# A change to a kernel

A Trainium2 kernel in raw Bass. Each change is traced through the code before it is run; then its result is given, and at the end why.

## The inputs

From the reference program:

~~~python
kernel_name = 'mk_vit_tower_d4_tok_img256_r4_88068c'
~~~

The reference program's inputs, by name, type and shape:

~~~text
x: float32 [128, 64, 64, 1]
L0_tok_p_w: float32 [32, 3]
L0_tok_p_b: float32 [32]
L0_tok_fw: float32 [4, 2, 32, 32, 12, 12, 2]
L0_tok_w1_w: float32 [4, 32, 32]
L0_tok_w1_b: float32 [4, 32]
L0_tok_w2_w: float32 [4, 32, 32]
L0_tok_w2_b: float32 [4, 32]
L0_tok_q1_w: float32 [4, 32]
L0_tok_q1_b: float32 [4]
L0_tok_q2_w: float32 [1, 4]
L0_tok_q2_b: float32 [1]
L0_attn_q_weight: float32 [64, 64]
L0_ffn_gate_w: float32 [64, 8]
L0_ffn_gate_b: float32 [8]
L0_ffn_w1: float32 [8, 64, 256]
L0_ffn_b1: float32 [8, 256]
L0_ffn_w2: float32 [8, 256, 64]
L0_ffn_b2: float32 [8, 64]
L1_attn_wqv_w: float32 [1536, 64]
L1_attn_wqv_b: float32 [1536]
L1_attn_wk: float32 [8, 64]
L1_attn_fanin_w: float32 [64, 64]
L1_attn_fanin_b: float32 [64]
L1_ffn_router_w: float32 [8, 64]
L1_ffn_w1: float32 [8, 64, 64]
L1_ffn_b1: float32 [8, 64]
L1_ffn_w2: float32 [8, 64, 64]
L1_ffn_b2: float32 [8, 64]
L2_attn_Wqkv: float32 [192, 64]
L2_attn_ln1_g: float32 [64]
L2_attn_ln1_b: float32 [64]
L2_attn_W1: float32 [64, 64]
L2_attn_b1: float32 [64]
L2_attn_W2: float32 [64, 64]
L2_attn_b2: float32 [64]
L2_attn_ln2_g: float32 [64]
L2_attn_ln2_b: float32 [64]
L2_ffn_Wr: float32 [64, 8]
L2_ffn_br: float32 [8]
L2_ffn_W1: float32 [8, 64, 128]
L2_ffn_b1: float32 [8, 128]
L2_ffn_W2: float32 [8, 128, 64]
L2_ffn_b2: float32 [8, 64]
L2_ffn_gamma: float32 [64]
L2_ffn_beta: float32 [64]
L3_attn_w_norm1: float32 [64]
L3_attn_w_qkv: float32 [64, 192]
L3_attn_w_out: float32 [64, 64]
L3_attn_b_out: float32 [64]
L3_attn_w_norm2: float32 [64]
L3_ffn_W_gat: float32 [64, 16]
L3_ffn_att_src: float32 [4, 4]
L3_ffn_att_dst: float32 [4, 4]
L3_ffn_b_gat: float32 [16]
L3_ffn_ln_gamma: float32 [16]
L3_ffn_ln_beta: float32 [16]
L3_ffn_W1: float32 [4, 64, 128]
L3_ffn_b1: float32 [4, 128]
L3_ffn_W2: float32 [4, 128, 64]
L3_ffn_b2: float32 [4, 64]
L3_ffn_edge_index: int32 [2, 262144]
~~~

## The kernel

This version passes the check below. Parts that the changes do not touch are left out, as marked.

~~~python
import itertools
import numpy as np
from contextlib import ExitStack, contextmanager
import concourse.bass as bass
from concourse import mybir
F32 = mybir.dt.float32
I32 = mybir.dt.int32
BF16 = mybir.dt.bfloat16
F16 = mybir.dt.float16
ALU = mybir.AluOpType
ACT = mybir.ActivationFunctionType
AX = mybir.AxisListType.X
P = 128
# ... lines 14 to 31 left out
        self.ident, self.ones, self.upto, self.before, self.iota = c["ident"], c["ones"], c["upto"], c["before"], c["iota"]
# ... lines 33 to 118 left out
    sp = np.zeros((4, KQ, KYG, KX, 2, GI))
# ... lines 120 to 842 left out
def pick_first_of(c, v, t, val, key, pick, tmp, e):
# ... lines 844 to 846 left out
    c.link(v.tensor_tensor(pick, val, bc(key, e), ALU.is_equal))
    c.link(v.tensor_tensor(pick, pick, order, ALU.mult))
    c.link(v.tensor_reduce(tmp, pick, AX, ALU.max))
    c.link(v.tensor_tensor(pick, pick, bc(tmp, e), ALU.is_equal))
# ... lines 851 to 1012 left out
def experts(t, name, make_gate, E, F, act_fn, w1, b1, w2, b2, pick, base, finish, gain=None, shift=None, beside=None, late=None):
# ... lines 1014 to 1019 left out
    with ExitStack() as ctx:
# ... lines 1021 to 1038 left out
        with t.stage(*names, *gate_sems, "f_loaded", "row_placed", "row_out", "pool_first0", "pool_first1") as (block, own, centred, squared, var_ready, std_ready, x_ready, xt_turned, xt_moved, l_done, each_ready,
# ... lines 1040 to 1063 left out
            def _(pe):
# ... lines 1065 to 1093 left out
                def spreads(p):
# ... lines 1095 to 1097 left out
                    if shared == 1:
                        for j in range(2):
# ... lines 1100 to 1102 left out
                            pe.matmul(g_bank[j][:, :], pick[half, 2 * v + j, :], gate_t[half, g % 2, :], start=True, stop=True).then_inc(g_spread, 1)
                    else:
                        if p >= 2:
                            pe.wait_ge(gated, 2 * (p - 1))
                        pe.matmul(g_bank[p % 2][:, :], pick[0:4 * E, v, :], gate_t[0:4 * E, g % 2, :], start=True, stop=True).then_inc(g_spread, 1)
# ... lines 1108 to 2176 left out
NODES = NB * S
EDGES = 262144
LISTED = EDGES + NODES
COLS = LISTED // P
RUN = 64
CHUNKS_E = LISTED // (P * RUN)
ROWS = LISTED // RUN
HD, EX = 4, 4
# ... lines 2185 to 2187 left out
PICKS = 7
TURNED = PICKS * PICK_COLS
ASKED = RUN - TURNED
# ... lines 2191 to 2348 left out
def graph_table(t, d, start, wg, att_src, att_dst, el, keep, flag, far, first, begin, tab):
    nc = t.nc
    CK = TILES // IT
    BANKS = -(-CHUNKS_E // 4)
    with ExitStack() as ctx:
# ... lines 2354 to 2357 left out
        bits = sb("bits", [P, CHUNKS_E, TURNED], I32)
        near = sb("near", [P, CHUNKS_E, TURNED])
        near_t = sb("near_t", [TURNED, CHUNKS_E * P], F16)
# ... lines 2361 to 2366 left out
        with t.stage(*names) as (block, asked, where_in, starts_kept, loaded, own, near_ready, near_turned, near_moved, near_kept, centred, squared, var_ready, std_ready,
# ... lines 2368 to 2385 left out
            def _(pe):
                def turn_near(b):
                    if b >= 2:
                        pe.wait_ge(near_moved, b - 1)
                    for c in range(4 * b, min(4 * b + 4, CHUNKS_E)):
# ... lines 2391 to 2415 left out
            def _(act):
                def move_near(b):
                    width = (min(4 * b + 4, CHUNKS_E) - 4 * b) * P
# ... lines 2419 to 2435 left out
            def _(v):
# ... lines 2437 to 2440 left out
                    c.link(v.tensor_tensor(prod[:], wg, a[0:D], ALU.mult))
                    c.link(v.tensor_reduce(tab_w[:, 16 + HD * n:16 + HD * (n + 1)], prod[:].rearrange("p (h e) -> p h e", e=EX), AX, ALU.add))
                v.wait_ge(loaded, 32)
                sources = el[:, 1:COLS + 1, 0].rearrange("p (c j) -> p c j", j=RUN)[:, :, ASKED:RUN]
                c.link(v.tensor_scalar(bits[:], sources, NEAR * P - 1, None, ALU.bitwise_and))
                v.tensor_copy(near[:], bits[:]).then_inc(near_ready, 1)
                v.wait_ge(near_ready, 1)
                def norm(i):
                    hi, xi = t.h[:, i * IT:(i + 1) * IT, :], x[:, i % 2]
                    c.link(v.tensor_reduce(mean, hi, AX, ALU.add))
                    c.link(v.tensor_scalar(mean, mean, -1.0 / D, None, ALU.mult))
                    if i >= 2:
                        v.wait_ge(xt_turned, G * (i - 1))
                    v.tensor_tensor(xi, hi, bc(mean, D), ALU.add).then_inc(centred, 1)
                    v.wait_ge(squared, i + 1)
                    c.link(v.tensor_reduce(var, t.n_tmp[:], AX, ALU.add))
                    v.tensor_scalar(var, var, 1.0 / D, 1e-5, ALU.mult, ALU.add).then_inc(var_ready, 1)
                    v.wait_ge(std_ready, i + 1)
                    c.link(v.reciprocal(mean, var))
                    v.tensor_tensor(xi, xi, bc(mean, D), ALU.mult).then_inc(x_ready, 1)
                    v.wait_ge(x_ready, i + 1)
                for i in range(CK):
                    norm(i)
                    if i == 0:
                        c.link(v.tensor_copy(nodef[:], el[:, :, 1]))
                        c.link(v.tensor_scalar(begin[:], nodef[:, 1:2], float(NODES - 1), None, ALU.min))
                        c.link(v.tensor_copy(first[:], begin[:]))
                    if i == 1:
                        c.link(v.tensor_tensor(keep[:], nodef[:, 1:COLS + 1], nodef[:, 0:COLS], ALU.is_equal))
                        c.link(v.tensor_scalar(flag[:], keep[:], -1.0, 1.0, ALU.mult, ALU.add))
                    if i == 2:
                        c.link(v.tensor_scalar(bits[:], sources, 9, None, ALU.logical_shift_right))
                        c.link(v.tensor_copy(far[:], bits[:]))
def graph_attention(t, d, start, wg, att_src, att_dst, b_gat, gamma, beta, scores):
    nc = t.nc
    NEG = -1e30
    with ExitStack() as outer:
        tail3 = t.sb("g_tail3", [P, 3, 20], ctx=outer)
        sb = lambda name, shape, dt=F32: t.sb("g_" + name, shape, dt, ctx=outer)
        el = sb("el", [P, COLS + 1, 2], I32)
        keep = sb("keep", [P, COLS])
        flag = sb("flag", [P, COLS])
        far = sb("far", [P, CHUNKS_E, TURNED])
        first = sb("first", [P, 1], I32)
        begin = sb("begin", [P, 1])
        tab = sb("tab", [P, TILES, TB])
        graph_table(t, d, start, wg, att_src, att_dst, el, keep, flag, far, first, begin, tab)
        with ExitStack() as ctx:
            GB, LR, HB, LEAD = 3, 6, 3, 2
            TURNS = CHUNKS_E * PICKS
            WIDE = PICK_COLS * P
            sb = lambda name, shape, dt=F32: t.sb("g_" + name, shape, dt, ctx=ctx)
            g = sb("g", [P, GB, RUN, TB])
            g0 = sb("g0", [P, TB])
            fence = sb("fence", [P, RUN])
            own_score = sb("own_score", [P, 2, HD, RUN])
            e = sb("e", [P, HD, RUN])
            a = sb("a", [P, HD, RUN])
            m = sb("m", [P, 2, HD, RUN + 1])
            r = sb("r", [P, HD, RUN])
            vals = sb("vals", [P, HD, EX, RUN])
            st = sb("st", [P, 2, RUN, HD, EX + 2])
            near = sb("near", [P, LR, WIDE], F16)
            hot = sb("hot", [P, HB, NEAR, WIDE], BF16)
            apart = sb("apart", [P, 2, WIDE], F16)
            parts = sb("parts", [P, NEAR, 3, HD * EX, FAR], BF16)
            left = sb("left", [P, NEAR, FAR, HD * EX])
            mask = sb("mask", [P, TURNED, FAR])
            prod = sb("prod", [P, PICK_COLS, HD * EX, FAR])
            part = sb("part", [P, TURNED, HD * EX])
            names = ["own", "em", "ee_ready", "st_ready", "even_kept", "odd_kept", "hot_near", "hot_far", "apart_done", "picked_out", "chosen", "table_split", "pool_first0", "pool_row0", "pool_row1", "pool_row2"]
            names += [f"near_in{n}" for n in range(LR)]
            with t.stage(*names) as (block, own, em, ee_ready, st_ready, even_sent, odd_sent, hot_v, hot_a, apart_done, picked, chosen, table_split, first_in, *rest):
                gathered, near_in = rest[0:GB], rest[GB:]
                state_sent = (even_sent, odd_sent)
                @block.sync
                def _(sp):
                    def near_to(lo, hi):
                        for n in range(lo, hi):
                            if n >= LR:
# ... lines 2521 to 2532 stand in the diff
                def _(p):
                    p.indirect_dma_start(out=g0[:], out_offset=None, in_=d["table"], in_offset=bass.IndirectOffsetOnAxis(ap=first[:, 0:1], axis=0)).then_inc(first_in, 16)
                    for c in range(CHUNKS_E):
                        if c >= GB:
                            p.wait_ge(st_ready, c - GB + 1)
                        for j in range(ASKED):
                            at = c * RUN + j + 1
                            p.indirect_dma_start(out=g[:, c % GB, j, :], out_offset=None, in_=d["table"], in_offset=bass.IndirectOffsetOnAxis(ap=el[:, at, 0:1], axis=0)).then_inc(gathered[c % GB], 16)
                    p.wait_ge(first_in, 16)
                    for k in range(GB):
                        p.wait_ge(gathered[k], 16 * ASKED * len(range(k, CHUNKS_E, GB)))
                @block.tensor
                def _(pe):
                    pe.wait_ge(table_split, 1)
                    for n in range(TURNS):
                        pe.wait_ge(hot_v, n + 1)
                        pe.wait_ge(hot_a, n + 1)
                        if n >= 4:
                            pe.wait_ge(chosen, n - 3)
                        for j in range(PICK_COLS):
                            out = t.bank[n % 4 * 2 + j // 2][:, j % 2 * 256:j % 2 * 256 + 256]
                            for k in range(NEAR):
                                for s in range(3):
                                    last = pe.matmul(out, hot[:, n % HB, k, j * P:(j + 1) * P], parts[:, k, s].rearrange("p f i -> p (f i)"), start=(k == 0 and s == 0), stop=(k == NEAR - 1 and s == 2))
                        last.then_inc(picked, 1)
                @block.scalar
                def _(act):
                    def hot_far(n):
                        act.wait_ge(near_in[n % LR], 16 * (n // LR + 1))
                        if n >= HB:
                            act.wait_ge(picked, n - HB + 1)
                        if n >= 1:
                            act.wait_ge(hot_a, n)
                        for k in range(2):
                            last = act.activation(apart[:, k], near[:, n % LR, :], ACT.Abs, bias=t.place[:, NEAR + 2 + k:NEAR + 3 + k])
                        last.then_inc(apart_done, 1)
                        act.wait_ge(apart_done, n + 1)
# ... lines 2570 to 2575 stand in the diff
                        if c >= 0:
# ... lines 2577 to 2584 stand in the diff
                    iota_far = t.iota[:, 0:FAR].unsqueeze(1).broadcast_to([P, TURNED, FAR])
                    def hot_near(n):
                        if n < TURNS:
                            v.wait_ge(near_in[n % LR], 16 * (n // LR + 1))
                            if n >= HB:
                                v.wait_ge(picked, n - HB + 1)
                            for k in range(2):
                                last = v.tensor_scalar(hot[:, n % HB, k, :], near[:, n % LR, :], t.place[:, k:k + 1], None, ALU.is_equal)
                            last.then_inc(hot_v, 1)
                    def mask_of(c):
                        q.link(v.tensor_tensor(mask[:], bc(far[:, c, :], FAR), iota_far, ALU.is_equal))
                    def choose(c, i):
                        n = PICKS * c + i
                        hot_near(n + LEAD)
                        v.wait_ge(picked, n + 1)
                        for b in range(2):
                            j = 2 * b
                            got = t.bank[n % 4 * 2 + b][:, :].rearrange("p (j f i) -> p j f i", j=2, f=HD * EX)
                            of = mask[:, PICK_COLS * i + j:PICK_COLS * i + j + 2, :].unsqueeze(2).broadcast_to([P, 2, HD * EX, FAR])
                            last = v.tensor_tensor(prod[:, j:j + 2], got, of, ALU.mult)
                        last.then_inc(chosen, 1)
                        v.wait_ge(chosen, n + 1)
                        at = ASKED + PICK_COLS * i
                        q.link(v.tensor_reduce(g[:, c % GB, at:at + PICK_COLS, 0:HD * EX], prod[:], AX, ALU.add))
                    def own_scores(c):
                        gp = g[:, c % GB, ASKED:RUN, :]
                        for k, w in enumerate((att_src, att_dst)):
                            q.link(v.tensor_tensor(part[:], gp[:, :, 0:HD * EX], w.unsqueeze(1).broadcast_to([P, TURNED, HD * EX]), ALU.mult))
                            q.link(v.tensor_reduce(gp[:, :, 16 + HD * k:16 + HD * (k + 1)], part[:].rearrange("p j (h e) -> p j h e", e=EX), AX, ALU.add))
                    t3 = tail3[:].rearrange("p a (h f) -> p a h f", f=EX + 1)
                    by_near = tab[:].rearrange("p (i n) f -> p n i f", n=NEAR)
                    for s in range(3):
                        for k in range(NEAR):
                            part_of = parts[:, k, s].rearrange("p f i -> p i f")
                            whole = by_near[:, k, :, 0:HD * EX] if s == 0 else left[:, k]
                            last = v.tensor_copy(part_of, whole)
                        q.link(last)
                        if s < 2:
                            for k in range(NEAR):
                                part_of = parts[:, k, s].rearrange("p f i -> p i f")
                                whole = by_near[:, k, :, 0:HD * EX] if s == 0 else left[:, k]
                                last = v.tensor_tensor(left[:, k], whole, part_of, ALU.subtract)
                            q.link(last)
                    v.sem_inc(table_split, 1)
                    for n in range(LEAD):
                        hot_near(n)
                    mask_of(0)
                    for i in range(PICKS):
                        choose(0, i)
                    own_scores(0)
                    for c in range(CHUNKS_E):
                        k, was = c % 2, 1 - c % 2
# ... lines 2637 to 2642 stand in the diff
                        v.wait_ge(gathered[c % GB], 16 * ASKED * (c // GB + 1))
                        q.link(v.tensor_tensor(a[:], gn[:, :, 20:24].rearrange("p j h -> p h j"), each(flag), ALU.mult))
                        for h in range(HD):
                            before = g0[:, 20 + h:21 + h] if c == 0 else own_score[:, was, h, RUN - 1:RUN]
                            last = v.tensor_tensor_scan(own_k[:, h, :], keep[:, now], a[:, h, :], before, ALU.mult, ALU.add)
# ... lines 2648 to 2653 stand in the diff
                        q.link(last)
                        q.link(v.tensor_copy(mk[:, :, 0:1], mk[:, :, 1:2] if c == 0 else m[:, was, :, RUN:RUN + 1]))
# ... lines 2656 to 2673 stand in the diff
                                last = v.tensor_tensor_scan(sk[:, :, h, f], r[:, h, :], new, before, ALU.mult, ALU.add)
# ... lines 2675 to 2683 stand in the diff
                    q.link(v.tensor_reduce(begin[:], flag[:], AX, ALU.max))
                    q.link(v.tensor_copy(tail3[:, 2, :], begin[:].broadcast_to([P, 20])))
        with ExitStack() as ctx:
            sb = lambda name, shape, dt=F32: t.sb("k_" + name, shape, dt, ctx=ctx)
            HALF = NODES // 2
            line = sb("line", [20, 3, P])
            mm = sb("mm", [20, P + 1])
            ww = sb("ww", [20, P])
            back = sb("back", [20, 2, P + 1])
            co = sb("co", [P, ST + 1])
            low = sb("low", [P, 3])
            x0 = sb("x0", [P, HALF], I32)
            x1 = sb("x1", [P, HALF], I32)
            pick = sb("pick", [P, NODES])
            end = sb("end", [P, TILES], I32)
            rowf = sb("rowf", [P, TILES])
            se = sb("se", [P, TILES, HD, EX + 2])
            sc_all = sb("sc", [P, TILES, ST + 1])
            mx = sb("mx", [P, TILES, HD])
            wa = sb("wa", [P, TILES, HD])
            wb = sb("wb", [P, TILES, HD])
            agg = sb("agg", [P, TILES, HD, EX])
            tmp = sb("tmp", [P, TILES, HD, EX])
            s1 = sb("s1", [P, TILES])
            s2 = sb("s2", [P, TILES])
            sc = sc_all[:, :, 0:ST].rearrange("p k (h f) -> p k h f", f=EX + 2)
            carry4 = co[:, 0:ST].rearrange("p (h f) -> p h f", f=EX + 2)
            with t.stage("f_loaded", "own", "staged", "pool_gathered", "turned", "add_done", "ex_done", "r_ready", "turn_done", "picked", "x_ready", "a_ready", "s_done", "s_moved", "diffs", "exped", "var_ready", "std_ready") as \
                    (block, loaded, own, staged, gathered, line_turned, row_diffs, row_exped, back_ready, back_turned, picked, floated, co_ready, sc_done, sc_moved, diffs, exped, var_ready, std_ready):
                @block.sync
                def _(sp):
                    for half in range(2):
                        if half:
                            sp.wait_ge(picked, 1)
                        for dst, off in ((x0, 0), (x1, 1)):
                            lo = half * HALF + off
                            sp.dma_start(dst[:], d["starts"][lo:lo + HALF].unsqueeze(0).broadcast_to([P, HALF])).then_inc(loaded, 16)
                    sp.wait_ge(loaded, 64)
                @block.gpsimd
                def _(p):
                    p.wait_ge(staged, 1)
                    for k in range(TILES):
                        p.indirect_dma_start(out=se[:, k].rearrange("p h f -> p (h f)"), out_offset=None, in_=d["states"], in_offset=bass.IndirectOffsetOnAxis(ap=end[:, k:k + 1], axis=0)).then_inc(gathered, 16)
                    p.wait_ge(gathered, 16 * TILES)
                @block.tensor
                def _(pe):
                    for k in range(3):
                        last = pe.transpose(t.bank[0][0:20, k * P:(k + 1) * P], tail3[:, k, :], t.ident[:, :])
                    last.then_inc(line_turned, 1)
                    pe.wait_ge(back_ready, 1)
                    for k in range(2):
                        last = pe.transpose(t.bank[1][:, k * 20:(k + 1) * 20], back[:, k, 0:P], t.ident[0:20, 0:20])
                    last.then_inc(back_turned, 1)
                    pe.wait_ge(co_ready, 1)
                    for b in range(4):
                        if b % 2 == 0:
                            pe.wait_ge(picked, b // 2 + 1)
                        for j in range(16):
                            k = b * 16 + j
                            last = pe.matmul(t.bank[2 + b][:, j * (ST + 1):(j + 1) * (ST + 1)], pick[:, k * P:(k + 1) * P], co[:], start=True, stop=True)
                        last.then_inc(sc_done, 1)
                @block.scalar
                def _(act):
                    act.wait_ge(row_diffs, 1)
                    act.activation(ww[:], ww[:], ACT.Exp).then_inc(row_exped, 1)
                    act.activation(line[:, 1, :], line[:, 1, :], ACT.Exp).then_inc(row_exped, 1)
                    for half in range(2):
                        act.wait_ge(loaded, 32 * (half + 1))
                        for x in (x0, x1):
                            act.activation(x[:].bitcast(F32), x[:], ACT.Copy).then_inc(floated, 1)
                    for b in range(4):
                        act.wait_ge(sc_done, b + 1)
                        act.activation(sc_all[:, 16 * b:16 * b + 16, :].rearrange("p k f -> p (k f)"), t.bank[2 + b][:, 0:16 * (ST + 1)], ACT.Copy).then_inc(sc_moved, 1)
                    act.wait_ge(diffs, 1)
                    act.activation(wa[:], wa[:], ACT.Exp).then_inc(exped, 1)
                    act.activation(wb[:], wb[:], ACT.Exp).then_inc(exped, 1)
                    act.wait_ge(var_ready, 1)
                    act.activation(s2[:], s2[:], ACT.Sqrt).then_inc(std_ready, 1)
                @block.vector
                def _(v):
# ... lines 2764 to 2792 left out
                    for half in range(2):
                        v.wait_ge(floated, 2 * (half + 1))
                        part = pick[:, half * HALF:(half + 1) * HALF]
# ... lines 2796 to 2873 left out
def tower_layout(inp):
# ... lines 2875 to 2887 left out
    for k, v in (("pick", one), ("pick_pairs", two), ("pick_four", one[0:4, 0:4])):
# ... lines 2889 to 2939 left out
def vit_tower(nc, const, fno_in, weights, edges, out):
    with ExitStack() as ctx:
# ... lines 2942 to 2947 left out
        for name, shape, dt in (("listed", [P, COLS, 2], I32), ("sorted1", [LISTED, 2], I32), ("sorted2", [LISTED + 1, 2], I32),
                                ("place1", [LISTED], I32), ("place2", [LISTED, 1], I32), ("starts", [NODES + 1], I32),
                                ("table", [NODES, TB], F32), ("states", [LISTED, ST], F32), ("carries", [ROWS + 1, ST], F32),
                                ("near", [CHUNKS_E * TURNED * P], F16)):
# ... lines 2952 to 2968 left out
        with ExitStack() as sending:
            by_row = Scatter(t, sending, "by_row", ranks.pos, ranks.by_column, d["sorted2"])
            experts(t, "e0", lambda ctx: TopOneGate(t, ctx, w["e0_gate"][:], w["e0_gate_b"][:]), 8, 256, ACT.Relu, w["e0_w1"], w["e0_b1"], w["e0_w2"], w["e0_b2"], w["pick"], None, "guard",
# ... lines 2972 to 2977 left out
            experts(t, "e2", lambda ctx: ImageGate(t, ctx, w["e2_gate"][:]), 8, 128, ACT.Gelu, w["e2_w1"], w["e2_b1"], w["e2_w2"], w["e2_b2"], w["pick"], "own", "norm", w["e2_gamma"][:], w["e2_beta"][:],
# ... lines 2979 to 3009 left out
~~~

## The check

Each version is built for the chip and then run in the instruction-level simulator with its race detector on. The run must end, and the outputs must be finite and agree with the reference within bounds. A version can fail by a data race, a semaphore race, a deadlock, NaN or inf, wrong values, a read of memory that it has not written, or a refusal by the build. The simulator fills memory that was never written with NaN and refuses most reads of bytes that still belong to an earlier tile.

## Change 1, to the kernel above

~~~diff
--- before.py
+++ after.py
@@ -2521,12 +2521,7 @@
                                 sp.wait_ge(hot_v, n - LR + 1)
                                 sp.wait_ge(hot_a, n - LR + 1)
                             sp.dma_start(near[:, n % LR, :], d["near"][n * WIDE:(n + 1) * WIDE].unsqueeze(0).broadcast_to([P, WIDE])).then_inc(near_in[n % LR], 16)
-                    ahead = lambda c: min(PICKS * (c + 1) + LR - 1, TURNS)
-                    near_to(0, ahead(-1))
-                    for c in range(CHUNKS_E):
-                        near_to(ahead(c - 1), ahead(c))
-                        sp.wait_ge(st_ready, c + 1)
-                        sp.dma_start(d["states"].rearrange("(p c j) f -> c p (j f)", p=P, j=RUN)[c], st[:, c % 2].rearrange("p j h f -> p (j h f)")).then_inc(state_sent[c % 2], 16)
+                    near_to(0, TURNS)
                     for k in range(2):
                         sp.wait_ge(state_sent[k], 16 * len(range(k, CHUNKS_E, 2)))
                 @block.gpsimd
@@ -2570,6 +2565,9 @@
                         for k in range(2):
                             last = act.activation(hot[:, n % HB, 2 + k, :], apart[:, k], ACT.Relu, scale=-1.0, bias=1.0)
                         last.then_inc(hot_a, 1)
+                    def state_out(c):
+                        act.wait_ge(st_ready, c + 1)
+                        act.dma_start(d["states"].rearrange("(p c j) f -> c p (j f)", p=P, j=RUN)[c], st[:, c % 2].rearrange("p j h f -> p (j h f)")).then_inc(state_sent[c % 2], 16)
                     for n in range(LEAD):
                         hot_far(n)
                     for c in range(-1, CHUNKS_E):
@@ -2577,8 +2575,11 @@
                             act.wait_ge(em, c + 1)
                             act.activation(r[:], r[:], ACT.Exp).then_inc(ee_ready, 1)
                             act.activation(e[:], e[:], ACT.Exp).then_inc(ee_ready, 1)
+                        if c >= 1:
+                            state_out(c - 1)
                         for n in range(PICKS * (c + 1) + LEAD, min(PICKS * (c + 2) + LEAD, TURNS)):
                             hot_far(n)
+                    state_out(CHUNKS_E - 1)
                 @block.vector
                 def _(v):
                     q = Chain(v, own)
@@ -2637,6 +2638,11 @@
                         now = slice(c * RUN, (c + 1) * RUN)
                         gn, mk, sk, own_k = g[:, c % GB], m[:, k], st[:, k], own_score[:, k]
                         each = lambda x: x[:, now].unsqueeze(1).broadcast_to([P, HD, RUN])
+                        def pick(i):
+                            if c + 1 < CHUNKS_E:
+                                choose(c + 1, i)
+                        if c + 1 < CHUNKS_E:
+                            mask_of(c + 1)
                         q.link(v.tensor_scalar(fence[:], flag[:, now], NEG, None, ALU.mult))
                         if c == 0:
                             v.wait_ge(first_in, 16)
@@ -2648,6 +2654,7 @@
                         q.link(last)
                         q.link(v.tensor_tensor(e[:], own_k, gn[:, :, 16:20].rearrange("p j h -> p h j"), ALU.add))
                         q.link(v.scalar_tensor_tensor(e[:], e[:], 0.2, e[:], ALU.mult, ALU.max))
+                        pick(0)
                         for h in range(HD):
                             before = NEG if c == 0 else m[:, was, h, RUN:RUN + 1]
                             last = v.tensor_tensor_scan(mk[:, h, 1:RUN + 1], fence[:], e[:, h, :], before, ALU.add, ALU.max)
@@ -2656,18 +2663,19 @@
                         q.link(v.tensor_tensor(r[:], mk[:, :, 0:RUN], mk[:, :, 1:RUN + 1], ALU.subtract))
                         q.link(v.tensor_tensor(r[:], r[:], each(keep), ALU.mult))
                         v.tensor_tensor(e[:], e[:], mk[:, :, 1:RUN + 1], ALU.subtract).then_inc(em, 1)
-                        if c + 1 < CHUNKS_E:
-                            mask_of(c + 1)
-                            choose(c + 1, 0)
+                        pick(1)
                         v.wait_ge(ee_ready, 2 * c + 2)
                         q.link(v.tensor_tensor(r[:], r[:], each(keep), ALU.mult))
                         for h in range(HD):
                             last = v.tensor_tensor(vals[:, h], gn[:, :, h * EX:(h + 1) * EX].rearrange("p j f -> p f j"),
                                                    e[:, h, :].unsqueeze(1).broadcast_to([P, EX, RUN]), ALU.mult)
                         q.link(last)
+                        pick(2)
                         if c >= 2:
                             v.wait_ge(state_sent[k], 16 * (c // 2))
                         for h in range(HD):
+                            if h >= 1:
+                                pick(2 + h)
                             for f in range(EX + 1):
                                 new = vals[:, h, f, :] if f < EX else e[:, h, :]
                                 before = 0.0 if c == 0 else st[:, was, RUN - 1, h, f:f + 1]
@@ -2675,9 +2683,8 @@
                         q.link(last)
                         q.link(v.tensor_copy(sk[:, :, :, EX + 1], mk[:, :, 1:RUN + 1].rearrange("p h j -> p j h")))
                         v.sem_inc(st_ready, 1)
+                        pick(6)
                         if c + 1 < CHUNKS_E:
-                            for i in range(1, PICKS):
-                                choose(c + 1, i)
                             own_scores(c + 1)
                     v.tensor_copy(t3[:, 0], sk[:, RUN - 1, :, 0:EX + 1])
                     v.tensor_copy(t3[:, 1], sk[:, RUN - 1, :, EX + 1:EX + 2].broadcast_to([P, HD, EX + 1]))
~~~

### Trace

**Step 1. The diff, hunk by hunk.**
- Hunk 1 (sync): `near_to(0, TURNS)` replaces the chunked prefetch; the `st` to `d["states"]` DMA leaves this queue. The final waits on `state_sent` stay. Touches `near`, `near_in`.
- Hunk 2 (scalar): new `state_out(c)`: waits `st_ready`, DMAs `st[:, c % 2]`, increments `state_sent[c % 2]`.
- Hunk 3 (scalar): `state_out(c - 1)` after the two Exps of chunk c, and `state_out(CHUNKS_E - 1)` at the end.
- Hunk 4 (vector): `pick(i)` wraps `choose(c + 1, i)`; `mask_of(c + 1)` moves to the top of the chunk.
- Hunk 5: `pick(0)` before the max scans, so before `em`.
- Hunk 6: `pick(1)` after `em`, `pick(2)` after `vals`, `pick(2 + h)` inside the state scans.
- Hunk 7: `pick(6)` after `st_ready`; the old loop over 1..6 goes.

**Step 2. Constants.** `NODES` is 8192 if `TILES` is 64: the scatter of 4 banks of 16 tiles gives 64 tiles of 128. Then `LISTED` = 270336, `CHUNKS_E` = 33, `TURNS` = 231. `HD` = 4, `PICKS` = 7.

**Step 3. Near prefetch.** Does the unchunked loop lose a guard? Turn n in slot n % 6 still waits `hot_v` and `hot_a` at n - 5, so turn 6 waits for 1, the readers of turn 0. Turn 230 waits for 225, the readers of turn 224 in the same slot, 2. The removed pacing only held the queue back for `st_ready`. Each `near_in[n % LR]` has one DMA in flight, because the next on it is issued after a consumer saw the full 16. The slot guard closes this.

**Step 4. State DMA from the scalar queue.** Is the source complete at issue? `act.wait_ge(st_ready, c + 1)` precedes it, and `v.sem_inc(st_ready, 1)` follows two `q.link` lines, on the last scan and on the copy of the max column. The body of `Chain` is left out; its use elsewhere as the read-after-write guard shows increment and wait. A plain copy from SBUF to DRAM is legal on this queue: the Trainium skill's DMA page makes DMAs issued from ACT hardware-generated, like those from SP. Shapes are the old ones.

Is each chunk sent once? The loop sends c - 1 for c = 1..32, that is 0..31, and the tail sends 32. Sync waits 16 * 17 on even and 16 * 16 on odd; chunks 0, 2, .. 32 are 17 and the odd ones 16. The counts meet.

**Step 5. Reuse of `st` and the semaphore.** Chunk c writes slot c % 2 after `v.wait_ge(state_sent[k], 16 * (c // 2))`. For c = 2 that is 16, met by chunk 0 alone. Could chunk 2's DMA raise the same semaphore early? It is issued after `st_ready` 3, which follows that wait. For c = 32 the wait is 256, sixteen earlier even chunks. One DMA per semaphore is in flight, so intermediate counts cannot mislead. The wait also stands before the first scan, and the inserted picks do not write `st`.

**Step 6. Do scalar and vector wait on each other?** Scalar trip c = -1 runs `hot_far` 2..8; with the lead, 0..8 are done before `em` 1. Vector chunk 0 runs `pick(0)`, turn 7, before its `em`. That needs `picked` 8, hence `hot_a` 8, which is `hot_far(7)`. It is already in the queue ahead of the `em` wait.

`pick(1)` is turn 8, `hot_far(8)`, also ahead. `pick(2)` is turn 9, produced in scalar trip 0, after `em` 1; vector has issued `em` before it. In general turns 7(c+1) and 7(c+1)+1 come from trip c - 1, and 7(c+1)+2 onwards from trip c. The `LEAD` of 2 matches exactly the two picks placed before the wait on `ee_ready`.

**Step 7. The new wait in the scalar trip.** Trip c calls `state_out(c - 1)`, needing `st_ready` c. Vector raises that at the end of chunk c - 1, before it can raise `em` c + 1, already seen. Trip 1: `st_ready` 1 was raised before `em` 2. Trip 32: `st_ready` 32 before `em` 33. So it never blocks the `hot_far` that `pick(2)` needs. Vector's `state_sent` wait in chunk 2 needs `state_out(0)`, issued in trip 1, after `em` 2. In chunk 32 it needs `state_out(30)`, in trip 31. Closed; the tail `state_out(32)` needs `st_ready` 33, which vector raises without needing scalar beyond `ee_ready` 66.

**Step 8. Remaining links of the ring.** For pick(0) of chunk 0, `hot_near(9)` waits `picked` 7, turn 6, which `choose(0, 6)` already waited for. Its `near_in[3]` needs near turn 9, waiting `hot_a` and `hot_v` 4. PE turn 7 waits `chosen` 4. Mid-run, c = 15: pick(0) is turn 112, `hot_near(114)` waits `picked` 112, PE turn 112 waits `chosen` 109; all earlier. `hot_far(113)` waits `picked` 111. At c = 31 the last turn is 230; `hot_near(231)` and `(232)` are skipped by `n < TURNS`, and scalar stops at `TURNS`. At c = 32 `pick` does nothing.

**Step 9. The mask and the pick order.** `mask_of(c + 1)` overwrites `mask` at the chunk's top. Its last readers were the multiplies of `choose(c, 6)`, finished by `v.wait_ge(chosen, n + 1)`. For chunk 0, `choose(0, 6)` precedes. The link completes it before pick(0). The picks run 0, 1, 2, then h = 1, 2, 3 give 3, 4, 5, then 6: each once and in order, so the `chosen` and `hot_v` counts hold.

**Step 10. Does an early pick damage `g`?** `pick` in chunk c writes slot (c + 1) % 3, rows `ASKED` to 63, columns 0..15. Chunk c reads slot c % 3. The earlier user of the target is chunk c - 2, whose reads ended with linked instructions. GpSimd writes only rows below `ASKED`. Sums read `prod`, whose writers are waited for by `chosen`. `own_scores(c + 1)` still follows pick(6), with the reduce linked, and precedes chunk c + 1's read of columns 16..23. GpSimd refills slot c % 3 for chunk c + 3 after `st_ready` c + 1.

**Step 11. Picks amid live values.** `e` and `r` are under Exp on scalar during pick(1); `choose` touches `hot`, `near`, `t.place`, `prod`, `mask`, `g`, PSUM only. The variable `last` inside `choose` is its own local, so `q.link(last)` after the scans still takes the final scan. Does `pick` collide with the later tile `pick`? The `def` makes it local to the vector function. Scans of head 0 are unlinked when pick(3) starts, but share no bytes with it; the next chunk's read of `st` follows the link. PSUM bank pairs remain guarded by `picked` and `chosen`. Lines 2637 on between hunks print the intervening code sufficiently; the stage's semaphore allocation is unseen and the names are unchanged.

**Step 12. Weighing.** No wait is lost and no buffer is freed early. The riskiest access is pick(0) before `em`, closed by `range(PICKS * (c + 1) + LEAD, ...)`, which already supplies its two leading turns; the state DMA is closed by `act.wait_ge(st_ready, c + 1)`. What remains is unseen treatment of the semaphore names for a scalar-issued DMA. A pass is expected.

Verdict before the run: it passes the check (chance of passing: 90 in 100).

### Result

The version passed the check. It also gave the right result on a Trainium2 chip.

## Why change 1 passed

A near version deadlocked:

~~~text
DeadlockException: Deadlock detected!
simulate(): machine quiescent with 5 timeline(s) still parked — deadlock:
  Core 0: DVE waits for SP, SP waits for DVE.
  Core 0: DVE is stuck at I-96536 (EventSemaphore, just before kernel.py:2592): near_in0 (Sem224) is 32 and must be >= 48. SP I-78301 (DMACopy, kernel.py:2523) would add 16, but comes 2 instructions after I-78298, where SP is stuck; 36 more instructions would add to it.
  Core 0: SP is stuck at I-78298 (DMACopy, kernel.py:2529): st_ready (Sem237) is 0 and must be >= 1. DVE I-96583 (EventSemaphore, just before kernel.py:2592) would add 1, but comes 34 instructions after I-96536, where DVE is stuck; 32 more instructions would add to it.
[cut]
~~~

From that version to this one:

~~~diff
--- before.py
+++ after.py
@@ -2522,10 +2522,5 @@
                                 sp.wait_ge(hot_a, n - LR + 1)
                             sp.dma_start(near[:, n % LR, :], d["near"][n * WIDE:(n + 1) * WIDE].unsqueeze(0).broadcast_to([P, WIDE])).then_inc(near_in[n % LR], 16)
-                    ahead = lambda c: min(PICKS * (c + 1) + LR - 1, TURNS)
-                    near_to(0, ahead(-1))
-                    for c in range(CHUNKS_E):
-                        near_to(ahead(c - 1), ahead(c))
-                        sp.wait_ge(st_ready, c + 1)
-                        sp.dma_start(d["states"].rearrange("(p c j) f -> c p (j f)", p=P, j=RUN)[c], st[:, c % 2].rearrange("p j h f -> p (j h f)")).then_inc(state_sent[c % 2], 16)
+                    near_to(0, TURNS)
                     for k in range(2):
                         sp.wait_ge(state_sent[k], 16 * len(range(k, CHUNKS_E, 2)))
@@ -2571,4 +2566,7 @@
                             last = act.activation(hot[:, n % HB, 2 + k, :], apart[:, k], ACT.Relu, scale=-1.0, bias=1.0)
                         last.then_inc(hot_a, 1)
+                    def state_out(c):
+                        act.wait_ge(st_ready, c + 1)
+                        act.dma_start(d["states"].rearrange("(p c j) f -> c p (j f)", p=P, j=RUN)[c], st[:, c % 2].rearrange("p j h f -> p (j h f)")).then_inc(state_sent[c % 2], 16)
                     for n in range(LEAD):
                         hot_far(n)
@@ -2578,6 +2576,9 @@
                             act.activation(r[:], r[:], ACT.Exp).then_inc(ee_ready, 1)
                             act.activation(e[:], e[:], ACT.Exp).then_inc(ee_ready, 1)
+                        if c >= 1:
+                            state_out(c - 1)
                         for n in range(PICKS * (c + 1) + LEAD, min(PICKS * (c + 2) + LEAD, TURNS)):
                             hot_far(n)
+                    state_out(CHUNKS_E - 1)
                 @block.vector
                 def _(v):
~~~

The tightest place is the supply of `near` turns to the picks that now run inside a chunk, before its `v.sem_inc(st_ready, 1)`. `near_to(0, TURNS)` keeps it right: sync issues each turn as soon as its slot is free, with no wait on `st_ready`.

The near version keeps `near_to(ahead(c - 1), ahead(c))` followed by `sp.wait_ge(st_ready, c + 1)`. For c = 0, `ahead(0)` is 7 + 6 - 1 = 12, so only turns 0 to 11 are issued before that wait. In chunk 0, `pick(3)` is turn 10 and calls `hot_near(12)`, which needs `near_in[0]` at 16 * (12 // 6 + 1) = 48. Turn 12 lies behind the wait, and the wait needs an `st_ready` that DVE raises only later. The message shows this: `near_in0` is 32 and must be 48, SP waits for `st_ready` 1, and DVE's own increment comes 34 instructions later.

The earlier kernel had the same sync lines. There only `choose(c + 1, 0)` preceded `st_ready`, and in chunk 0 it asked for turn 9.

The `st` store moves to scalar. Trip c waits for `st_ready` c, which precedes the already seen `em` c + 1, so no new ring forms. The rule comes from the code: a queue's later instruction cannot pass its own wait.

The trace in hindsight. Step 3 decided it: the slot guard alone now paces the prefetch. Steps 6 to 8 show that scalar and PE supply every turn without a ring.

Step 12 ranks `pick(0)` as the main risk, while the near run stopped at what `pick(3)` asks for, turn 12. Step 3 says the removed pacing "only held the queue back for `st_ready`" and never asks what keeping it would have done; step 8 stops at near turn 9.

Step 2 inferred `TILES`; the message supports 33 and 231: slot 0 has 39 loads, 2 done, 1 pending, 36 more, and `st_ready` has 1 + 32. Steps 4 and 11 rested on the left-out `Chain` and stage code. The pass settles the doubt about the scalar-issued DMA.

To carry over. When work is moved ahead of a semaphore increment, list the inputs that the moved work consumes and check that no producer queue issues them only after waiting for that same increment. Count the prefetch lead against the furthest turn asked for before the increment.
